# A change to a kernel

A Trainium2 kernel in raw Bass. Each change is traced through the code before it is run; then its result is given, and at the end why.

## The inputs

The reference program's inputs, by name, type and shape:

~~~text
L0_attn_x: float32 [1, 4096, 256]
L0_attn_w_q: float32 [256, 256]
L0_attn_w_k: float32 [256, 256]
L0_attn_w_v: float32 [256, 256]
L0_attn_w_o: float32 [256, 256]
L0_ffn_w_gate: float32 [704, 256]
L0_ffn_w_up: float32 [704, 256]
L0_ffn_w_down: float32 [256, 704]
~~~

## The kernel

This version passes the check below.

~~~python
from contextlib import ExitStack
import concourse.bass as bass
from concourse import mybir
F32 = mybir.dt.float32
BF16 = mybir.dt.bfloat16
U32 = mybir.dt.uint32
ALU = mybir.AluOpType
ACT = mybir.ActivationFunctionType
AX = mybir.AxisListType
P = 128
TOK = 4096
E = 256
KE = E // P
NT = TOK // P
HEADS = 16
HD = E // HEADS
INNER = 704
BLOCK = 16
XB = E // BLOCK
HB = INNER // BLOCK
HALF = INNER // 2
KI = 6
LAST = INNER - 5 * P
EPS = 1e-5
NP = 3
Q_RUNS = [(0, 0, 3), (3, 0, 2), (5, 0, 1)]
K_RUNS = [(0, 0, 1), (1, 0, 1), (2, 0, 1), (3, 1, 1), (4, 1, 1), (5, 2, 1)]
ROWS = HD * 6
SHIFT = 2
QB = 512
NQB = TOK // QB
QT = QB // P
KT = TOK // P
UNITS = HEADS * NQB
VW = 32
EXPONENT = 0x7F800000
MAGIC = 1.5 * 2.0 ** 22
NUDGE = 1.0 - 2.0 ** -22
def wait(engine, sem, value):
    if not isinstance(value, int) or value > 0:
        engine.wait_ge(sem, value)
def blocks(ap):
    return ap.rearrange("p (b k) -> p b k", k=BLOCK)
class Quant:
    STEPS = 7
    def __init__(self, src, n, amax, scale, inv, t, e, step, base, sem_free=None, free=0):
        self.src, self.n, self.amax, self.scale, self.inv = src, n, amax, scale, inv
        self.t, self.e, self.step, self.base = t, e, step, base
        self.sem_free, self.free = sem_free, free
    def spread(self, ap):
        return ap.unsqueeze(2).to_broadcast([ap.shape[0], self.n, BLOCK])
def quantise(v, *quants):
    for k in range(Quant.STEPS):
        for q in quants:
            if k:
                v.wait_ge(q.step, q.base + k)
            if k == 0:
                ins = v.tensor_reduce(q.amax, blocks(q.src), AX.X, ALU.max, apply_absolute_value=True)
            elif k == 1:
                wait(v, q.sem_free, q.free)
                ins = v.tensor_scalar(q.scale, q.amax, 1.0 / 6.0, 1e-12, ALU.mult, ALU.max)
            elif k == 2:
                ins = v.reciprocal(q.inv, q.scale)
            elif k == 3:
                ins = v.scalar_tensor_tensor(blocks(q.t), blocks(q.src), NUDGE, q.spread(q.inv),
                                             ALU.mult, ALU.mult)
            elif k == 4:
                ins = v.tensor_scalar(q.e.bitcast(U32), q.t.bitcast(U32), EXPONENT, None, ALU.bitwise_and)
            elif k == 5:
                ins = v.tensor_scalar(q.e, q.e, 1.0, MAGIC, ALU.max, ALU.mult)
            else:
                ins = v.tensor_tensor(q.t, q.t, q.e, ALU.add)
            ins.then_inc(q.step, 1)
def scaled_codes(g, dst, codes, q, code_sem, code_count, done):
    g.wait_ge(q.step, q.base + Quant.STEPS)
    g.tensor_tensor(codes, q.t, q.e, ALU.subtract).then_inc(code_sem, 1)
    g.wait_ge(code_sem, code_count)
    g.tensor_tensor(blocks(dst), blocks(codes), q.spread(q.scale), ALU.mult).then_inc(done, 1)
class Layout:
    pass
def memory(nc, ctx):
    m = Layout()
    def sb(name, shape, dt=F32):
        return ctx.enter_context(nc.sbuf_tensor(name, shape, dt))
    m.x = sb("x", [P, NT, E])
    m.ident = sb("ident", [P, P])
    m.w_gu = sb("w_gu", [P, KE, 2 * INNER])
    m.w_dn = sb("w_dn", [P, KI, E])
    m.v = sb("v", [P, KT, HEADS, HD])
    m.w_qkv = sb("w_qkv", [P, KE, 3 * E])
    m.w_o = sb("w_o", [P, KE, E])
    m.cos, m.sin = sb("cos", [P, NT, HD]), sb("sin", [P, NT, HD])
    m.y = sb("y", [P, UNITS, QT, HD])
    m.stats = sb("stats", [P, NT, 6])
    m.mean = sb("mean", [P, NT, 2])
    m.rstd = sb("rstd", [P, NT])
    return m
def prepare(nc, m, w_gu, w_down, x_in, ident_in, wqkv, cos_in, sin_in, wo):
    with ExitStack() as ctx:
        def sb(name, shape, dt=F32):
            return ctx.enter_context(nc.sbuf_tensor(name, shape, dt))
        GU = 2 * INNER // P
        gu = sb("wp_gu", [P, GU, E])
        dn = sb("wp_dn", [P, KE, INNER])
        gu_t, gu_e, gu_codes = (sb("wp_gu_" + n, [P, GU, E]) for n in ("t", "e", "codes"))
        dn_t, dn_e, dn_codes = (sb("wp_dn_" + n, [P, KE, INNER]) for n in ("t", "e", "codes"))
        gu_amax, gu_scale, gu_inv = (sb("wp_gu_" + n, [P, GU, XB]) for n in ("amax", "scale", "inv"))
        dn_amax, dn_scale, dn_inv = (sb("wp_dn_" + n, [P, KE, HB]) for n in ("amax", "scale", "inv"))
        ps = ctx.enter_context(nc.psum_tensor("wp_ps", [P, 4, 4 * P], F32))
        CUTS = [(0, 4), (4, 8), (8, GU)]
        PIECES = len(CUTS) + 1
        s_load = [ctx.enter_context(nc.semaphore(f"wp_load{i}")) for i in range(PIECES)]
        s_step = [ctx.enter_context(nc.semaphore(f"wp_step{i}")) for i in range(PIECES)]
        XC = 4
        s_x = [ctx.enter_context(nc.semaphore(f"wp_x{i}")) for i in range(XC)]
        s_ident = ctx.enter_context(nc.semaphore("wp_ident"))
        s_later = ctx.enter_context(nc.semaphore("wp_later"))
        s_code = ctx.enter_context(nc.semaphore("wp_code"))
        s_quant = ctx.enter_context(nc.semaphore("wp_quant"))
        s_turn = ctx.enter_context(nc.semaphore("wp_turn"))
        s_copy = ctx.enter_context(nc.semaphore("wp_copy"))
        block = ctx.enter_context(nc.Block())
        def flat(ap):
            return ap.rearrange("p g k -> p (g k)")
        def part(i, gu_buffer, dn_buffer):
            return flat(gu_buffer[:, CUTS[i][0]:CUTS[i][1], :] if i < len(CUTS) else dn_buffer[:])
        def quantisation(i):
            w = part(i, gu, dn)
            return Quant(w, w.shape[1] // BLOCK, part(i, gu_amax, dn_amax), part(i, gu_scale, dn_scale),
                         part(i, gu_inv, dn_inv), part(i, gu_t, dn_t), part(i, gu_e, dn_e), s_step[i], 0)
        banks = []
        for i, (lo, hi) in enumerate(CUTS):
            for k in range(KE):
                banks.append((i, [(gu[:, g, k * P:(k + 1) * P], P) for g in range(lo, hi)],
                              m.w_gu[:, k, lo * P:hi * P]))
        for c in range(0, KI - 2, 2):
            banks.append((PIECES - 1, [(dn[:, o, d * P:(d + 1) * P], P) for d in (c, c + 1) for o in range(KE)],
                          m.w_dn[:, c:c + 2, :].rearrange("p c n -> p (c n)")))
        for c in range(KI - 2, KI):
            n = P if c < KI - 1 else LAST
            banks.append((PIECES - 1, [(dn[:, o, c * P:c * P + n], n) for o in range(KE)],
                          m.w_dn[0:n, c, :]))
        @block.sync
        def _(sp):
            rows = w_gu.rearrange("(g p) k -> p g k", p=P)
            for i, (lo, hi) in enumerate(CUTS):
                sp.dma_start(gu[:, lo:hi, :], rows[:, lo:hi, :]).then_inc(s_load[i], 16)
            sp.dma_start(dn[:], w_down.rearrange("(g p) k -> p g k", p=P)).then_inc(s_load[-1], 16)
            sp.dma_start(m.ident[:], ident_in).then_inc(s_ident, 16)
            tiles = x_in.rearrange("(t p) k -> p t k", p=P)
            for i in range(XC):
                lo, hi = NT // XC * i, NT // XC * (i + 1)
                sp.dma_start(m.x[:, lo:hi, :], tiles[:, lo:hi, :]).then_inc(s_x[i], 16)
            sp.dma_start(m.w_qkv[:], wqkv.rearrange("(k p) n -> p k n", p=P)).then_inc(s_later, 16)
            sp.dma_start(m.w_o[:], wo.rearrange("(k p) n -> p k n", p=P)).then_inc(s_later, 16)
            sp.dma_start(m.cos[:], cos_in).then_inc(s_later, 16)
            sp.dma_start(m.sin[:], sin_in).then_inc(s_later, 16)
            sp.wait_ge(s_later, 64)
        @block.vector
        def _(v):
            for i in range(0, PIECES, 2):
                v.wait_ge(s_load[i], 16)
                v.wait_ge(s_load[i + 1], 16)
                quantise(v, quantisation(i), quantisation(i + 1))
            for n in range(NT):
                if n % (NT // XC) == 0:
                    v.wait_ge(s_x[n // (NT // XC)], 16)
                v.bn_stats(m.stats[:, n, :], m.x[:, n, :])
        @block.gpsimd
        def _(g):
            for i in range(PIECES):
                scaled_codes(g, part(i, gu, dn), part(i, gu_codes, dn_codes), quantisation(i),
                             s_code, i + 1, s_quant)
        @block.tensor
        def _(pe):
            pe.wait_ge(s_ident, 16)
            for n, (i, sources, _) in enumerate(banks):
                pe.wait_ge(s_quant, i + 1)
                if n >= 4:
                    pe.wait_ge(s_copy, n - 3)
                for j, (src, rows) in enumerate(sources):
                    mm = pe.transpose(ps[0:rows, n % 4, j * P:(j + 1) * P], src, m.ident[:])
                mm.then_inc(s_turn, 1)
        @block.scalar
        def _(a):
            for n, (_, sources, dst) in enumerate(banks):
                a.wait_ge(s_turn, n + 1)
                a.copy(dst, ps[0:sources[0][1], n % 4, 0:len(sources) * P]).then_inc(s_copy, 1)
def layernorm_stats(nc, m, name):
    with ExitStack() as ctx:
        root = ctx.enter_context(nc.sbuf_tensor(name + "_root", [P, NT], F32))
        s_step = ctx.enter_context(nc.semaphore(name + "_step"))
        s_var = ctx.enter_context(nc.semaphore(name + "_var"))
        s_root = ctx.enter_context(nc.semaphore(name + "_root"))
        block = ctx.enter_context(nc.Block())
        @block.vector
        def _(v):
            for t in range(NT):
                v.bn_aggr(m.mean[:, t, :], m.stats[:, t, :]).then_inc(s_step, 1)
            v.wait_ge(s_step, NT)
            v.tensor_scalar(root[:], m.mean[:, :, 1], EPS, None, ALU.add).then_inc(s_var, 1)
            v.wait_ge(s_root, 1)
            v.reciprocal(m.rstd[:], root[:]).then_inc(s_step, 1)
        @block.scalar
        def _(a):
            a.wait_ge(s_var, 1)
            a.activation(root[:], root[:], ACT.Sqrt).then_inc(s_root, 1)
def ffn(nc, m, name, out=None):
    with ExitStack() as ctx:
        def sb(n, shape, dt=F32):
            return ctx.enter_context(nc.sbuf_tensor(f"{name}_{n}", shape, dt))
        def sem(n):
            return ctx.enter_context(nc.semaphore(f"{name}_{n}"))
        xn = sb("xn", [P, E])
        x_t, x_e, x_r, x_q = (sb(n, [P, E]) for n in ("x_t", "x_e", "x_r", "x_q"))
        x_amax, x_inv = sb("x_amax", [P, XB]), sb("x_inv", [P, XB])
        x_scale = sb("x_scale", [P, XB])
        x_turned = sb("x_turned", [P, KE, P])
        silu = sb("silu", [P, INNER])
        h = sb("h", [P, INNER])
        h_t, h_e, h_r, h_q = (sb(n, [P, INNER]) for n in ("h_t", "h_e", "h_r", "h_q"))
        h_amax, h_inv = sb("h_amax", [P, HB]), sb("h_inv", [P, HB])
        h_scale = sb("h_scale", [P, HB])
        h_turned = sb("h_turned", [P, KI, P])
        ps_x = ctx.enter_context(nc.psum_tensor(name + "_ps_x", [P, 512], F32))
        ps_gu = ctx.enter_context(nc.psum_tensor(name + "_ps_gu", [P, 4, 512], F32))
        ps_h = ctx.enter_context(nc.psum_tensor(name + "_ps_h", [P, 2, 512], F32))
        ps_d = ctx.enter_context(nc.psum_tensor(name + "_ps_d", [P, 512], F32))
        s_x_step, s_h_step, s_xn = sem("x_step"), sem("h_step"), sem("xn")
        s_x_codes, s_x_quant, s_x_turn, s_x_copy = (sem("x_" + n) for n in ("codes", "quant", "turn", "copy"))
        s_gate, s_up, s_silu, s_h = sem("gate"), sem("up"), sem("silu"), sem("h")
        s_h_codes, s_h_quant, s_h_turn, s_h_copy = (sem("h_" + n) for n in ("codes", "quant", "turn", "copy"))
        s_down, s_added, s_out = sem("down"), sem("added"), sem("out")
        block = ctx.enter_context(nc.Block())
        gate = ps_gu[:, 0:2, 0:HALF]
        up = ps_gu[:, 2:4, 0:HALF]
        def x_quantisation(i):
            return Quant(xn[:], XB, x_amax[:], x_scale[:], x_inv[:], x_t[:], x_e[:],
                         s_x_step, Quant.STEPS * i, s_x_quant, i)
        def h_quantisation(i):
            return Quant(h[:], HB, h_amax[:], h_scale[:], h_inv[:], h_t[:], h_e[:],
                         s_h_step, Quant.STEPS * i, s_h_quant, i)
        @block.vector
        def _(v):
            def normalise(i):
                v.tensor_scalar(xn[:], m.x[:, i, :], m.mean[:, i, 0:1], m.rstd[:, bass.ds(i, 1)],
                                ALU.subtract, ALU.mult).then_inc(s_xn, 1)
            def x_codes(i):
                v.wait_ge(s_xn, i + 1)
                return x_quantisation(i)
            def hidden(i):
                v.wait_ge(s_silu, i + 1)
                v.wait_ge(s_up, i + 1)
                v.tensor_tensor(h[:].rearrange("p (a b) -> p a b", a=2), up,
                                silu[:].rearrange("p (a b) -> p a b", a=2), ALU.mult).then_inc(s_h, 1)
            def h_codes(i):
                v.wait_ge(s_h, i + 1)
                return h_quantisation(i)
            def add(i):
                v.wait_ge(s_down, i + 1)
                v.scalar_tensor_tensor(m.x[:, i, :], ps_d[:, 0:E], 0.5, m.x[:, i, :],
                                       ALU.mult, ALU.add).then_inc(s_added, 1)
                if out is None:
                    v.wait_ge(s_added, i + 1)
                    v.bn_stats(m.stats[:, i, :], m.x[:, i, :])
            for i in range(2):
                normalise(i)
                quantise(v, x_codes(i))
            normalise(2)
            hidden(0)
            quantise(v, x_codes(2), h_codes(0))
            normalise(3)
            hidden(1)
            quantise(v, x_codes(3), h_codes(1))
            normalise(4)
            with v.Fori(2, NT - 3) as i:
                hidden(i)
                quantise(v, x_codes(i + 2), h_codes(i))
                add(i - 2)
                normalise(i + 3)
            for i in range(NT - 3, NT):
                hidden(i)
                if i == NT - 3:
                    quantise(v, x_codes(i + 2), h_codes(i))
                else:
                    quantise(v, h_codes(i))
                add(i - 2)
            add(NT - 2)
            add(NT - 1)
        @block.gpsimd
        def _(g):
            def x_quant(i):
                wait(g, s_x_turn, i)
                scaled_codes(g, x_q[:], x_r[:], x_quantisation(i), s_x_codes, i + 1, s_x_quant)
            def h_quant(i):
                wait(g, s_h_turn, i)
                scaled_codes(g, h_q[:], h_r[:], h_quantisation(i), s_h_codes, i + 1, s_h_quant)
            x_quant(0)
            x_quant(1)
            with g.Fori(2, NT) as i:
                x_quant(i)
                h_quant(i - 2)
            h_quant(NT - 2)
            h_quant(NT - 1)
        @block.tensor
        def _(pe):
            def turn_x(i):
                pe.wait_ge(s_x_quant, i + 1)
                wait(pe, s_x_copy, i)
                for k in range(KE):
                    mm = pe.transpose(ps_x[:, k * P:(k + 1) * P], x_q[:, k * P:(k + 1) * P], m.ident[:])
                mm.then_inc(s_x_turn, 1)
            def product(c):
                for k in range(KE):
                    mm = pe.matmul(ps_gu[:, c, 0:HALF], x_turned[:, k, :],
                                   m.w_gu[:, k, c * HALF:(c + 1) * HALF], start=(k == 0), stop=(k == KE - 1))
                return mm
            def gate_product(i):
                pe.wait_ge(s_x_copy, i + 1)
                wait(pe, s_silu, i)
                product(0)
                product(1).then_inc(s_gate, 1)
            def up_product(i):
                wait(pe, s_h, i)
                product(2)
                product(3).then_inc(s_up, 1)
            def turn_h(i):
                pe.wait_ge(s_h_quant, i + 1)
                wait(pe, s_h_copy, i)
                for c in range(KI):
                    n = P if c < KI - 1 else LAST
                    mm = pe.transpose(ps_h[0:n, c // 4, (c % 4) * P:(c % 4 + 1) * P],
                                      h_q[:, c * P:c * P + n], m.ident[:])
                mm.then_inc(s_h_turn, 1)
            def down(i):
                pe.wait_ge(s_h_copy, i + 1)
                wait(pe, s_added, i)
                for c in range(KI):
                    n = P if c < KI - 1 else LAST
                    mm = pe.matmul(ps_d[:, 0:E], h_turned[0:n, c, :], m.w_dn[0:n, c, :],
                                   start=(c == 0), stop=(c == KI - 1))
                mm.then_inc(s_down, 1)
            turn_x(0)
            for i in range(2):
                gate_product(i)
                up_product(i)
                turn_x(i + 1)
            with pe.Fori(2, NT - 1) as i:
                gate_product(i)
                turn_h(i - 2)
                up_product(i)
                turn_x(i + 1)
                down(i - 2)
            gate_product(NT - 1)
            turn_h(NT - 3)
            up_product(NT - 1)
            down(NT - 3)
            for i in (NT - 2, NT - 1):
                turn_h(i)
                down(i)
        @block.scalar
        def _(a):
            def copy_x(i):
                a.wait_ge(s_x_turn, i + 1)
                wait(a, s_up, i)
                a.copy(x_turned[:].rearrange("p k q -> p (k q)"), ps_x[:, 0:E]).then_inc(s_x_copy, 1)
            def silu_gate(i):
                a.wait_ge(s_gate, i + 1)
                wait(a, s_h, i)
                a.activation(silu[:].rearrange("p (a b) -> p a b", a=2), gate, ACT.Silu).then_inc(s_silu, 1)
            def copy_h(i):
                a.wait_ge(s_h_turn, i + 1)
                wait(a, s_down, i)
                a.copy(h_turned[:, 0:4, :].rearrange("p k q -> p (k q)"), ps_h[:, 0, :])
                a.copy(h_turned[:, 4, :], ps_h[:, 1, 0:P])
                a.copy(h_turned[0:LAST, 5, :], ps_h[0:LAST, 1, P:2 * P]).then_inc(s_h_copy, 1)
            copy_x(0)
            for i in range(2):
                silu_gate(i)
                copy_x(i + 1)
            with a.Fori(2, NT - 1) as i:
                copy_h(i - 2)
                silu_gate(i)
                copy_x(i + 1)
            copy_h(NT - 3)
            silu_gate(NT - 1)
            copy_h(NT - 2)
            copy_h(NT - 1)
        if out is not None:
            @block.sync
            def _(sp):
                with sp.Fori(0, NT) as i:
                    sp.wait_ge(s_added, i + 1)
                    sp.dma_start(out[i, :, :], m.x[:, i, :]).then_inc(s_out, 16)
                sp.wait_ge(s_out, 16 * NT)
def project(nc, m, q_parts, k_parts):
    with ExitStack() as ctx:
        def sb(n, shape, dt=F32):
            return ctx.enter_context(nc.sbuf_tensor("pj_" + n, shape, dt))
        def sem(n):
            return ctx.enter_context(nc.semaphore("pj_" + n))
        G = E // P
        J = 2 * G
        w, cos, sin = m.w_qkv, m.cos, m.sin
        xn = sb("xn", [P, QT, E])
        x_turned = sb("x_turned", [P, QT, KE, P])
        straight, crossed, rot = (sb(n, [P, 2, 2 * E]) for n in ("straight", "crossed", "rot"))
        rest = sb("rest", [P, J, QB])
        parts = sb("parts", [P, J, NP, QB], BF16)
        ps_x = ctx.enter_context(nc.psum_tensor("pj_ps_x", [P, 512], F32))
        ps_v = ctx.enter_context(nc.psum_tensor("pj_ps_v", [P, 512], F32))
        ps_qk = ctx.enter_context(nc.psum_tensor("pj_ps_qk", [P, 2, 2 * E], F32))
        ps_job = ctx.enter_context(nc.psum_tensor("pj_ps_job", [P, J, QB], F32))
        s_norm, s_turn, s_copy, s_qkv, s_vcopy = (
            sem(n) for n in ("norm", "turn", "copy", "qkv", "vcopy"))
        s_prod, s_rot, s_rturn, s_p0, s_rest, s_p1, s_p2 = (
            sem(n) for n in ("prod", "rot", "rturn", "p0", "rest", "p1", "p2"))
        s_put = [sem(f"put{j}") for j in range(J)]
        block = ctx.enter_context(nc.Block())
        def heads(ap):
            return ap.rearrange("p (h d) -> p h d", d=HD)
        def pairs(ap, which):
            return ap.rearrange("p (h i two) -> p h i two", two=2, i=HD // 2)[:, :, :, which]
        @block.sync
        def _(sp):
            with sp.Fori(0, NQB) as c:
                for j in range(J):
                    sp.wait_ge(s_p2, J * c + j + 1)
                    dst = (q_parts, k_parts)[j // G]
                    sp.dma_start(dst[c, j % G], parts[:, j, :, :]).then_inc(s_put[j], 16)
            for j in range(J):
                sp.wait_ge(s_put[j], 16 * NQB)
        @block.tensor
        def _(pe):
            def turn_x(n, t):
                pe.wait_ge(s_norm, n + 1)
                wait(pe, s_copy, n)
                for k in range(KE):
                    mm = pe.transpose(ps_x[:, k * P:(k + 1) * P], xn[:, t, k * P:(k + 1) * P], m.ident[:])
                mm.then_inc(s_turn, 1)
            def qkv(n, t):
                pe.wait_ge(s_copy, n + 1)
                wait(pe, s_prod, n - 1)
                wait(pe, s_vcopy, n)
                for k in range(KE):
                    pe.matmul(ps_qk[:, t % 2, :], x_turned[:, t, k, :], w[:, k, 0:2 * E],
                              start=(k == 0), stop=(k == KE - 1))
                for k in range(KE):
                    mm = pe.matmul(ps_v[:, 0:E], x_turned[:, t, k, :], w[:, k, 2 * E:3 * E],
                                   start=(k == 0), stop=(k == KE - 1))
                mm.then_inc(s_qkv, 1)
            def turn_rot(n, t, c):
                pe.wait_ge(s_rot, n + 1)
                if t == 0:
                    wait(pe, s_rest, J * c)
                for j in range(J):
                    mm = pe.transpose(ps_job[:, j, t * P:(t + 1) * P], rot[:, t % 2, j * P:(j + 1) * P],
                                      m.ident[:])
                mm.then_inc(s_rturn, 1)
            def chunk(c, first=False, last=False):
                for t in range(QT):
                    n = QT * c + t
                    qkv(n, t)
                    if not (last and t == QT - 1):
                        turn_x(n + 1, (t + 1) % QT)
                    if not (first and t == 0):
                        turn_rot(n - 1, (t - 1) % QT, c if t else c - 1)
            turn_x(0, 0)
            chunk(0, first=True)
            with pe.Fori(1, NQB - 1) as c:
                chunk(c)
            chunk(NQB - 1, last=True)
            turn_rot(NT - 1, QT - 1, NQB - 1)
        @block.vector
        def _(v):
            def normalise(n, t):
                wait(v, s_turn, n - QT + 1)
                v.tensor_scalar(xn[:, t, :], m.x[:, n, :], m.mean[:, n, 0:1], m.rstd[:, bass.ds(n, 1)],
                                ALU.subtract, ALU.mult).then_inc(s_norm, 1)
            def rotate(n, t):
                b = t % 2
                v.wait_ge(s_qkv, n + 1)
                wait(v, s_rot, n - 1)
                v.tensor_tensor(heads(straight[:, b, :]), heads(ps_qk[:, b, :]),
                                cos[:, n, :].unsqueeze(1).to_broadcast([P, 2 * HEADS, HD]), ALU.mult)
                for d in range(2):
                    ins = v.tensor_tensor(pairs(crossed[:, b, :], d), pairs(ps_qk[:, b, :], 1 - d),
                                          sin[:, n, d * (HD // 2):(d + 1) * (HD // 2)].unsqueeze(1)
                                          .to_broadcast([P, 2 * HEADS, HD // 2]), ALU.mult)
                ins.then_inc(s_prod, 1)
            def rests(c):
                for j in range(J):
                    v.wait_ge(s_p0, J * c + j + 1)
                    v.tensor_tensor(rest[:, j, :], ps_job[:, j, :], parts[:, j, 0, :],
                                    ALU.subtract).then_inc(s_rest, 1)
            def chunk(c, first=False, last=False):
                for t in range(QT):
                    n = QT * c + t
                    if not (last and t >= QT - 2):
                        normalise(n + 2, (t + 2) % QT)
                    rotate(n, t)
                    if t == 0 and not first:
                        rests(c - 1)
            for n in range(2):
                normalise(n, n)
            chunk(0, first=True)
            with v.Fori(1, NQB - 1) as c:
                chunk(c)
            chunk(NQB - 1, last=True)
            rests(NQB - 1)
        @block.gpsimd
        def _(g):
            def add(n, t):
                b = t % 2
                g.wait_ge(s_prod, n + 1)
                wait(g, s_rturn, n - 1)
                g.tensor_tensor(rot[:, b, :], straight[:, b, :], crossed[:, b, :], ALU.add).then_inc(s_rot, 1)
            def third(c, j):
                g.wait_ge(s_p1, J * c + j + 1)
                g.tensor_tensor(parts[:, j, 2, :], rest[:, j, :], parts[:, j, 1, :],
                                ALU.subtract).then_inc(s_p2, 1)
            def chunk(c, first=False):
                for t in range(QT):
                    add(QT * c + t, t)
                    if not first:
                        if t in (1, 2):
                            third(c - 1, 2 * t - 2)
                            third(c - 1, 2 * t - 1)
            chunk(0, first=True)
            with g.Fori(1, NQB) as c:
                chunk(c)
            for j in range(J):
                third(NQB - 1, j)
        @block.scalar
        def _(a):
            def copy_x(n, t):
                a.wait_ge(s_turn, n + 1)
                wait(a, s_qkv, n - QT + 1)
                a.copy(x_turned[:, t, :, :].rearrange("p k q -> p (k q)"), ps_x[:, 0:E]).then_inc(s_copy, 1)
            def copy_v(n):
                a.wait_ge(s_qkv, n + 1)
                a.copy(m.v[:, n, :, :].rearrange("p h d -> p (h d)"), ps_v[:, 0:E]).then_inc(s_vcopy, 1)
            def first_part(c, j):
                if j == 0:
                    a.wait_ge(s_rturn, QT * (c + 1))
                wait(a, s_put[j], 16 * c)
                a.copy(parts[:, j, 0, :], ps_job[:, j, :]).then_inc(s_p0, 1)
            def second_part(c, j):
                a.wait_ge(s_rest, J * c + j + 1)
                a.copy(parts[:, j, 1, :], rest[:, j, :]).then_inc(s_p1, 1)
            def chunk(c, first=False, last=False):
                for t in range(QT):
                    n = QT * c + t
                    if not (last and t == QT - 1):
                        copy_x(n + 1, (t + 1) % QT)
                    copy_v(n)
                    if not first:
                        if t == 0:
                            for j in range(J):
                                first_part(c - 1, j)
                        elif t < 3:
                            second_part(c - 1, 2 * t - 2)
                            second_part(c - 1, 2 * t - 1)
            copy_x(0, 0)
            chunk(0, first=True)
            with a.Fori(1, NQB - 1) as c:
                chunk(c)
            chunk(NQB - 1, last=True)
            for j in range(J):
                first_part(NQB - 1, j)
            for j in range(J):
                second_part(NQB - 1, j)
def attend(nc, m, q_parts, k_parts):
    with ExitStack() as ctx:
        def sb(n, shape, dt=F32):
            return ctx.enter_context(nc.sbuf_tensor("at_" + n, shape, dt))
        def sem(n):
            return ctx.enter_context(nc.semaphore("at_" + n))
        keys = sb("keys", [P, 2, TOK], BF16)
        q_max = sb("q_max", [P, 2, QB], BF16)
        q_exp = sb("q_exp", [P, 2, QB], BF16)
        vh = sb("vh", [P, 2, KT, VW])
        probs = sb("probs", [P, 8, QB])
        maxes = sb("maxes", [P, 2, QT, 4])
        neg = sb("neg", [P, QT])
        shift = sb("shift", [P, 32], BF16)
        shift_t = sb("shift_t", [P, 2, 32], BF16)
        sums = sb("sums", [P, QB])
        total = sb("total", [P, QT, HD + 1])
        inv = sb("inv", [P, QT])
        warm = sb("warm", [P, 1])
        ps_max = ctx.enter_context(nc.psum_tensor("at_ps_max", [P, 2, 1024], F32))
        ps_exp = ctx.enter_context(nc.psum_tensor("at_ps_exp", [P, 3, 512], F32))
        ps_sum = ctx.enter_context(nc.psum_tensor("at_ps_sum", [P, 512], F32))
        s_init = sem("init")
        s_keys = [sem("keys0"), sem("keys1")]
        s_q_max = [sem("q_max0"), sem("q_max1")]
        s_q_exp = [sem("q_exp0"), sem("q_exp1")]
        s_scored, s_reduced = sem("scored"), sem("reduced")
        s_neg, s_parts, s_shift = (sem(n) for n in ("neg", "parts", "shift"))
        s_shifted = sem("shifted")
        s_exp = sem("exp")
        s_weighted = sem("weighted")
        s_total, s_inv = sem("total"), sem("inv")
        s_sums, s_turned, s_y = sem("sums"), sem("turned"), sem("y")
        s_vh, s_vh_one = sem("vh"), sem("vh_one")
        block = ctx.enter_context(nc.Block())
        Q_LOADS = 16 * len(Q_RUNS)
        Q_EXP_LOADS = Q_LOADS + 16 * 4
        K_LOADS = 16 * len(K_RUNS)
        PAIRS = 16
        GROUPS = KT // 4
        EXP_BANK = (0, 1, 0, 2)
        TURN = 4
        COPY = PAIRS - 3
        def max_slot(u, pair, slot):
            if isinstance(u, int) and u < 2:
                return pair % 2
            return (slot + pair + (pair >= TURN)) % 2
        def sum_slot(slot):
            return (slot + TURN) % 2
        @block.sync
        def _(sp):
            def load_keys(h, slot):
                for row, first, n in K_RUNS:
                    sp.dma_start(keys[row * HD:(row + n) * HD, slot, :],
                                 k_parts[h, first:first + n, :, :]).then_inc(s_keys[slot], 16)
            def load_q(buffer, sems, h, j, slot):
                for row, first, n in Q_RUNS:
                    sp.dma_start(buffer[row * HD:(row + n) * HD, slot, :],
                                 q_parts[h + j // NQB, j % NQB, first:first + n, :, :]).then_inc(sems[slot], 16)
            def put_shift(u, slot):
                sp.wait_ge(s_shift, u + 1)
                for b in range(4):
                    sp.dma_start(q_exp[ROWS:ROWS + SHIFT, slot, :]
                                 .rearrange("s (i q) -> s i q", i=QT)[:, :, 32 * b:32 * b + 32],
                                 shift_t[32 * b:32 * b + SHIFT * QT, slot, :]).then_inc(s_q_exp[slot], 16)
            def step(h, j, slot, last=False):
                u = NQB * h + j
                r = j % 2
                if j == 1 and not last:
                    wait(sp, s_shifted, KT * NQB * h)
                    load_keys(h + 1, 1 - slot)
                if not (last and j >= NQB - 3):
                    sp.wait_ge(s_scored, PAIRS * (u + 2))
                    load_q(q_max, s_q_max, h, j + 3, (r + 1) % 2)
                if not (last and j == NQB - 1):
                    wait(sp, s_shifted, KT * u)
                    load_q(q_exp, s_q_exp, h, j + 1, (r + 1) % 2)
                    put_shift(u + 1, (r + 1) % 2)
            load_keys(0, 0)
            for u in range(2):
                load_q(q_max, s_q_max, 0, u, u)
            sp.wait_ge(s_scored, PAIRS)
            load_q(q_max, s_q_max, 0, 2, 0)
            load_q(q_exp, s_q_exp, 0, 0, 0)
            put_shift(0, 0)
            for j in range(NQB):
                step(0, j, 0)
            with sp.Fori(0, HEADS // 2 - 1) as pair:
                for slot in (1, 0):
                    for j in range(NQB):
                        step(2 * pair + 2 - slot, j, slot)
            for j in range(NQB):
                step(HEADS - 1, j, 1, last=True)
        @block.gpsimd
        def _(g):
            g.memset(sums[:], 0.0).then_inc(s_sums, 1)
            for slot in range(2):
                g.memset(vh[:, slot, :, HD:HD + 1], 1.0).then_inc(s_vh_one, 1)
                g.memset(vh[:, slot, :, HD + 1:VW], 0.0).then_inc(s_vh_one, 1)
            for slot in range(2):
                g.tensor_copy(vh[:, slot, :, 0:HD], m.v[:, :, slot, :]).then_inc(s_vh, 1)
            def split(u):
                g.wait_ge(s_neg, 2 * u + 2)
                g.tensor_tensor(shift[:, QT:2 * QT], neg[:], shift[:, 0:QT], ALU.subtract).then_inc(s_parts, 1)
            def copy_v(h, slot):
                g.wait_ge(s_weighted, GROUPS * NQB * (h - 1))
                g.tensor_copy(vh[:, slot, :, 0:HD], m.v[:, :, h, :]).then_inc(s_vh, 1)
            for u in range(NQB + 4):
                split(u)
            with g.Fori(1, HEADS // 2 - 1) as pair:
                for slot in range(2):
                    copy_v(2 * pair + slot, slot)
                    for j in range(NQB):
                        split(NQB * (2 * pair - 1 + slot) + 4 + j)
            for slot in range(2):
                copy_v(HEADS - 2 + slot, slot)
                for u in range(NQB * (HEADS - 3 + slot) + 4, NQB * (HEADS - 2 + slot) + 4):
                    split(u)
            for u in range(UNITS - NQB + 4, UNITS):
                split(u)
        @block.tensor
        def _(pe):
            def score(u, n, slot, key_slot):
                i, c = n // 8, n % 8
                pair = n // 2
                if n % 2 == 0:
                    first = isinstance(u, int) and u < 2
                    if pair == TURN + 1 and not first:
                        pe.wait_ge(s_total, u)
                    else:
                        wait(pe, s_reduced, PAIRS * u + pair - (0 if pair == TURN and not first else 1))
                mm = pe.matmul(ps_max[:, max_slot(u, pair, slot), (n % 2) * 512:(n % 2 + 1) * 512],
                               q_max[0:ROWS, slot, i * P:(i + 1) * P],
                               keys[0:ROWS, key_slot, c * 512:(c + 1) * 512], start=True, stop=True)
                if n % 2:
                    mm.then_inc(s_scored, 1)
            def shifted(u, t, slot, key_slot):
                wait(pe, s_exp, KT * u + t + (1, -1)[t % 2])
                pe.matmul(ps_exp[:, EXP_BANK[t % 4], :], keys[0:ROWS + SHIFT, key_slot, t * P:(t + 1) * P],
                          q_exp[0:ROWS + SHIFT, slot, :], start=True, stop=True).then_inc(s_shifted, 1)
            def weigh(u, g, vslot):
                pe.wait_ge(s_exp, KT * u + 4 * g + 4 + 2)
                if g == 0:
                    pe.wait_ge(s_sums, u + 1)
                for q in range(4):
                    t = 4 * g + q
                    mm = pe.matmul(ps_sum[32 * q:32 * q + VW, :], vh[:, vslot, t, :], probs[:, t % 8, :],
                                   start=(g == 0), stop=(g == GROUPS - 1), tile_position=(0, 32 * q))
                mm.then_inc(s_weighted, 1)
            def finish(u, slot, reduced):
                pe.wait_ge(s_sums, u + 2)
                pe.wait_ge(s_total, u + 2)
                pe.wait_ge(s_reduced, reduced)
                for i in range(QT):
                    mm = pe.transpose(ps_max[:, slot, i * P:(i + 1) * P], sums[:, i * P:(i + 1) * P], m.ident[:])
                mm.then_inc(s_turned, 1)
            def begin(u, r, k, uses, before=None, k_before=None):
                pe.wait_ge(s_q_exp[r], Q_EXP_LOADS * (uses + 1))
                for q in range(4):
                    shifted(u, q, r, k)
                    if q == 1 and before is not None:
                        weigh(before, GROUPS - 1, k_before)
            def step(h, u, r, k, half, uses, tail=None):
                score_k = k if tail is None else 1 - k
                score_keys = half + 1 if tail is None else half + 1 + k
                pe.wait_ge(s_vh, h + 1)
                pe.wait_ge(s_q_max[r], Q_LOADS * (uses + 2))
                pe.wait_ge(s_keys[score_k], K_LOADS * score_keys)
                for g in range(1, GROUPS + 1):
                    if g < GROUPS:
                        for q in range(4):
                            shifted(u, 4 * g + q, r, k)
                            if q == 1:
                                weigh(u, g - 1, k)
                                if 2 * (g - 1) == TURN:
                                    finish(u - 1, sum_slot(r), PAIRS * (u + 2) + TURN - 1)
                    else:
                        begin(u + 1, 1 - r, 1 - k if tail == 1 else k, uses + r, u, k)
                    for n in range(4):
                        score(u + 2, 4 * (g - 1) + n, r, score_k)
            def last_step(u, r, k, uses, more):
                for g in range(1, GROUPS):
                    for q in range(4):
                        shifted(u, 4 * g + q, r, k)
                        if q == 1:
                            weigh(u, g - 1, k)
                    if 2 * g == TURN:
                        finish(u - 1, sum_slot(r), PAIRS * UNITS)
                if more:
                    begin(u + 1, 1 - r, k, uses + r, u, k)
                else:
                    weigh(u, GROUPS - 1, k)
                    finish(u, sum_slot(1 - r), PAIRS * UNITS)
            pe.wait_ge(s_keys[0], K_LOADS)
            for u in range(2):
                pe.wait_ge(s_q_max[u], Q_LOADS)
                for n in range(2 * PAIRS):
                    score(u, n, u, 0)
            pe.wait_ge(s_init, 2)
            pe.wait_ge(s_vh_one, 4)
            begin(0, 0, 0, 0)
            def head(h, k, half, last=False):
                with pe.Fori(0, NQB // 2 - 1) as j:
                    for r in range(2):
                        step(h, NQB * h + 2 * j + r, r, k, half, (NQB // 2) * h + j)
                for r in range(2):
                    u, uses = NQB * h + NQB - 2 + r, (NQB // 2) * h + NQB // 2 - 1
                    if last:
                        last_step(u, r, k, uses, more=(r == 0))
                    else:
                        step(h, u, r, k, half, uses, tail=r)
            with pe.Fori(0, HEADS // 2 - 1) as half:
                for k in range(2):
                    head(2 * half + k, k, half)
            half = HEADS // 2 - 1
            head(2 * half, 0, half)
            head(2 * half + 1, 1, half, last=True)
        @block.scalar
        def _(a):
            a.activation(warm[:], m.ident[:, 0:1], ACT.Exp).then_inc(s_exp, 2)
            def unit(u):
                for t in range(KT):
                    a.wait_ge(s_shifted, KT * u + t + 1)
                    if t % 4 == 0:
                        wait(a, s_weighted, GROUPS * u + t // 4 - 1)
                    a.activation(probs[:, t % 8, :], ps_exp[:, EXP_BANK[t % 4], :], ACT.Exp, scale=0.25).then_inc(s_exp, 1)
            unit(0)
            with a.Fori(1, UNITS) as u:
                unit(u)
        @block.vector
        def _(v):
            v.memset(inv[:], 0.0).then_inc(s_total, 2)
            v.memset(shift[:], 0.0).then_inc(s_init, 1)
            v.memset(keys[ROWS:P, :, :], 1.0).then_inc(s_init, 1)
            v.wait_ge(s_init, 2)
            def transposed_shift(u, slot, before):
                v.wait_ge(s_parts, u + 1)
                wait(v, s_q_exp[slot], Q_EXP_LOADS * before)
                v.transpose(shift_t[:, slot, :], shift[:]).then_inc(s_shift, 1)
            def copy_sums(u):
                v.wait_ge(s_weighted, GROUPS * (u + 1))
                v.wait_ge(s_turned, u + 1)
                v.tensor_copy(sums[:], ps_sum[:]).then_inc(s_sums, 1)
            def add_groups(u, slot):
                v.wait_ge(s_turned, u + 2)
                wait(v, s_y, u)
                v.tensor_reduce(total[:], ps_max[:, slot, 0:512]
                                .rearrange("p (i g d) -> p i d g", i=QT, g=4)[:, :, 0:HD + 1, :],
                                AX.X, ALU.add).then_inc(s_total, 1)
            def invert(u):
                v.wait_ge(s_total, u + 3)
                v.reciprocal(inv[:], total[:, :, HD]).then_inc(s_inv, 1)
            def divide(u):
                v.wait_ge(s_inv, u + 1)
                v.tensor_tensor(m.y[:, u, :, :], total[:, :, 0:HD],
                                inv[:].unsqueeze(2).to_broadcast([P, QT, HD]), ALU.mult).then_inc(s_y, 1)
            def negate(u, slot):
                v.wait_ge(s_reduced, PAIRS * (u + 1))
                wait(v, s_shift, u)
                v.tensor_reduce(neg[:], maxes[:, slot, :, :], AX.X, ALU.max, negate=True).then_inc(s_neg, 1)
                v.tensor_reduce(shift[:, 0:QT], maxes[:, slot, :, :], AX.X, ALU.max, negate=True).then_inc(s_neg, 1)
            def maximum(u, slot, pair, done=None):
                more = not isinstance(u, int) or u > 0
                for n in range(PAIRS):
                    v.wait_ge(s_scored, PAIRS * u + n + 1)
                    v.tensor_reduce(maxes[:, slot, n // 4, n % 4:n % 4 + 1], ps_max[:, max_slot(u, n, slot), :],
                                    AX.X, ALU.max).then_inc(s_reduced, 1)
                    if n == TURN + 1 and more:
                        negate(u - 1, 1 - slot)
                    if n == TURN + 3 and more:
                        transposed_shift(u - 1, 1 - slot, pair + slot - 1)
                    if done is not None:
                        if n == TURN - 1:
                            add_groups(done, sum_slot(slot))
                        if n == TURN + 5:
                            invert(done)
                        if n == TURN + 7:
                            divide(done)
                    if n == COPY and (not isinstance(u, int) or u > 1):
                        copy_sums(u - 2)
            maximum(0, 0, 0)
            maximum(1, 1, 0)
            maximum(2, 0, 1)
            maximum(3, 1, 1, 0)
            with v.Fori(2, UNITS // 2) as pair:
                for r in range(2):
                    maximum(2 * pair + r, r, pair, 2 * pair + r - 3)
            negate(UNITS - 1, 1)
            transposed_shift(UNITS - 1, 1, UNITS // 2 - 1)
            for u, slot in ((UNITS - 3, 0), (UNITS - 2, 1), (UNITS - 1, 0)):
                if u > UNITS - 3:
                    copy_sums(u)
                add_groups(u, sum_slot(slot))
                invert(u)
                divide(u)
def add_attention(nc, m):
    with ExitStack() as ctx:
        def sb(n, shape, dt=F32):
            return ctx.enter_context(nc.sbuf_tensor("wo_" + n, shape, dt))
        def sem(n):
            return ctx.enter_context(nc.semaphore("wo_" + n))
        w = m.w_o
        tile = sb("tile", [P, QT, HEADS, HD])
        turned = sb("turned", [P, QT, KE * P])
        ps_t = ctx.enter_context(nc.psum_tensor("wo_ps_t", [P, QT, 512], F32))
        ps_o = ctx.enter_context(nc.psum_tensor("wo_ps_o", [P, QT, 512], F32))
        s_tile, s_turn, s_copy, s_out, s_add = (sem(n) for n in ("tile", "turn", "copy", "out", "add"))
        block = ctx.enter_context(nc.Block())
        y = m.y[:].rearrange("p (h c) i d -> p h c i d", c=NQB)
        @block.tensor
        def _(pe):
            def chunk(c):
                for i in range(QT):
                    n = QT * c + i
                    pe.wait_ge(s_tile, n + 1)
                    wait(pe, s_copy, n - QT + 1)
                    for k in range(KE):
                        mm = pe.transpose(ps_t[:, i, k * P:(k + 1) * P],
                                          tile[:, i, :, :].rearrange("p h d -> p (h d)")[:, k * P:(k + 1) * P],
                                          m.ident[:])
                    mm.then_inc(s_turn, 1)
                for i in range(QT):
                    n = QT * c + i
                    pe.wait_ge(s_copy, n + 1)
                    wait(pe, s_add, n - QT + 1)
                    for k in range(KE):
                        mm = pe.matmul(ps_o[:, i, 0:E], turned[:, i, k * P:(k + 1) * P], w[:, k, :],
                                       start=(k == 0), stop=(k == KE - 1))
                    mm.then_inc(s_out, 1)
            chunk(0)
            with pe.Fori(1, NQB) as c:
                chunk(c)
        @block.scalar
        def _(a):
            def chunk(c):
                for i in range(QT):
                    n = QT * c + i
                    a.wait_ge(s_turn, n + 1)
                    wait(a, s_out, n - QT + 1)
                    a.copy(turned[:, i, :], ps_t[:, i, 0:E]).then_inc(s_copy, 1)
            chunk(0)
            with a.Fori(1, NQB) as c:
                chunk(c)
        @block.gpsimd
        def _(g):
            def chunk(c):
                for i in range(QT):
                    n = QT * c + i
                    wait(g, s_turn, n - QT + 1)
                    g.tensor_copy(tile[:, i, :, :], y[:, :, c, i, :]).then_inc(s_tile, 1)
            chunk(0)
            with g.Fori(1, NQB) as c:
                chunk(c)
        @block.vector
        def _(v):
            def chunk(c):
                for i in range(QT):
                    n = QT * c + i
                    v.wait_ge(s_out, n + 1)
                    v.tensor_tensor(m.x[:, n, :], ps_o[:, i, 0:E], m.x[:, n, :], ALU.add).then_inc(s_add, 1)
                    v.wait_ge(s_add, n + 1)
                    v.bn_stats(m.stats[:, n, :], m.x[:, n, :])
            with v.Fori(0, NQB) as c:
                chunk(c)
def macaron(nc, x, w_gu, w_down, wqkv, wo, cos, sin, ident, out):
    q_parts = nc.dram_tensor("q_parts", [NP, E, TOK], BF16).ap()
    k_parts = nc.dram_tensor("k_parts", [NP, E, TOK], BF16).ap()
    with ExitStack() as ctx:
        m = memory(nc, ctx)
        prepare(nc, m, w_gu, w_down, x, ident, wqkv, cos, sin, wo)
        layernorm_stats(nc, m, "ln1")
        ffn(nc, m, "ffn1")
        layernorm_stats(nc, m, "ln2")
        project(nc, m, *(a.rearrange("n (g d) (c q) -> c g d n q", d=P, q=QB)
                                         for a in (q_parts, k_parts)))
        attend(nc, m, q_parts.rearrange("n (h d) (c q) -> h c n d q", d=HD, q=QB),
               k_parts.rearrange("n (h d) q -> h n d q", d=HD))
        add_attention(nc, m)
        layernorm_stats(nc, m, "ln3")
        ffn(nc, m, "ffn2", out.rearrange("(t p) k -> t p k", p=P))
def kernel(**inputs):
    import numpy as np
    import concourse.bacc as bacc
    from concourse.bass_utils import run_bass_kernel_spmd
    def w(name):
        return np.asarray(inputs["L0_" + name])
    angles = np.power(np.float32(10000.0), np.float32(2.0) * np.arange(HD // 2, dtype=np.float32) / np.float32(HD))
    theta = np.arange(TOK, dtype=np.float32)[:, None] * angles[None, :]
    cos = np.repeat(np.cos(theta), 2, axis=1).reshape(NT, P, HD).transpose(1, 0, 2)
    sin = np.concatenate([-np.sin(theta), np.sin(theta)], axis=1).reshape(NT, P, HD).transpose(1, 0, 2)
    arrays = {
        "x": w("attn_x").reshape(TOK, E),
        "w_gu": np.concatenate([w("ffn_w_gate"), w("ffn_w_up")]), "w_down": w("ffn_w_down"),
        "wqkv": np.concatenate([w("attn_w_q").T, w("attn_w_k").T, w("attn_w_v").T], axis=1),
        "wo": w("attn_w_o").T,
        "cos": cos, "sin": sin, "ident": np.eye(P, dtype=np.float32),
    }
    arrays = {n: np.ascontiguousarray(a) for n, a in arrays.items()}
    nc = bacc.Bacc("TRN2", target_bir_lowering=False, num_devices=1)
    args = {n: nc.dram_tensor("in_" + n, a.shape, mybir.dt.from_np(a.dtype), kind="ExternalInput").ap()
            for n, a in arrays.items()}
    out = nc.dram_tensor("out", (TOK, E), F32, kind="ExternalOutput").ap()
    macaron(nc, out=out, **args)
    r = run_bass_kernel_spmd(nc, [{"in_" + n: a for n, a in arrays.items()}], core_ids=[0])
    return r.results[0]["out"].reshape(1, TOK, E)
~~~

## The check

Each version is built for the chip and then run in the instruction-level simulator with its race detector on. The run must end, and the outputs must be finite and agree with the reference within bounds. A version can fail by a data race, a semaphore race, a deadlock, NaN or inf, wrong values, a read of memory that it has not written, or a refusal by the build. The simulator fills memory that was never written with NaN and refuses most reads of bytes that still belong to an earlier tile.

## Change 1, to the kernel above

~~~diff
--- before.py
+++ after.py
@@ -90,6 +90,8 @@
     m.w_qkv = sb("w_qkv", [P, KE, 3 * E])
     m.w_o = sb("w_o", [P, KE, E])
     m.cos, m.sin = sb("cos", [P, NT, HD]), sb("sin", [P, NT, HD])
+    m.keys = sb("keys", [P, 2, TOK], BF16)
+    m.vh = sb("vh", [P, 2, KT, VW])
     m.y = sb("y", [P, UNITS, QT, HD])
     m.stats = sb("stats", [P, NT, 6])
     m.mean = sb("mean", [P, NT, 2])
@@ -102,8 +104,8 @@
         GU = 2 * INNER // P
         gu = sb("wp_gu", [P, GU, E])
         dn = sb("wp_dn", [P, KE, INNER])
-        gu_t, gu_e, gu_codes = (sb("wp_gu_" + n, [P, GU, E]) for n in ("t", "e", "codes"))
-        dn_t, dn_e, dn_codes = (sb("wp_dn_" + n, [P, KE, INNER]) for n in ("t", "e", "codes"))
+        gu_t, gu_e = (sb("wp_gu_" + n, [P, GU, E]) for n in ("t", "e"))
+        dn_t, dn_e = (sb("wp_dn_" + n, [P, KE, INNER]) for n in ("t", "e"))
         gu_amax, gu_scale, gu_inv = (sb("wp_gu_" + n, [P, GU, XB]) for n in ("amax", "scale", "inv"))
         dn_amax, dn_scale, dn_inv = (sb("wp_dn_" + n, [P, KE, HB]) for n in ("amax", "scale", "inv"))
         ps = ctx.enter_context(nc.psum_tensor("wp_ps", [P, 4, 4 * P], F32))
@@ -115,6 +117,7 @@
         s_x = [ctx.enter_context(nc.semaphore(f"wp_x{i}")) for i in range(XC)]
         s_ident = ctx.enter_context(nc.semaphore("wp_ident"))
         s_later = ctx.enter_context(nc.semaphore("wp_later"))
+        s_ones = ctx.enter_context(nc.semaphore("wp_ones"))
         s_code = ctx.enter_context(nc.semaphore("wp_code"))
         s_quant = ctx.enter_context(nc.semaphore("wp_quant"))
         s_turn = ctx.enter_context(nc.semaphore("wp_turn"))
@@ -168,8 +171,12 @@
                 v.bn_stats(m.stats[:, n, :], m.x[:, n, :])
         @block.gpsimd
         def _(g):
+            g.memset(m.keys[ROWS:P, :, :], 1.0).then_inc(s_ones, 1)
+            g.wait_ge(s_ones, 1)
+            g.memset(m.vh[:, :, :, HD:HD + 1], 1.0)
+            g.memset(m.vh[:, :, :, HD + 1:VW], 0.0)
             for i in range(PIECES):
-                scaled_codes(g, part(i, gu, dn), part(i, gu_codes, dn_codes), quantisation(i),
+                scaled_codes(g, part(i, gu, dn), part(i, gu_t, dn_t), quantisation(i),
                              s_code, i + 1, s_quant)
         @block.tensor
         def _(pe):
@@ -441,10 +448,10 @@
             def qkv(n, t):
                 pe.wait_ge(s_copy, n + 1)
                 wait(pe, s_prod, n - 1)
-                wait(pe, s_vcopy, n)
                 for k in range(KE):
                     pe.matmul(ps_qk[:, t % 2, :], x_turned[:, t, k, :], w[:, k, 0:2 * E],
                               start=(k == 0), stop=(k == KE - 1))
+                wait(pe, s_vcopy, n)
                 for k in range(KE):
                     mm = pe.matmul(ps_v[:, 0:E], x_turned[:, t, k, :], w[:, k, 2 * E:3 * E],
                                    start=(k == 0), stop=(k == KE - 1))
@@ -576,10 +583,9 @@
             return ctx.enter_context(nc.sbuf_tensor("at_" + n, shape, dt))
         def sem(n):
             return ctx.enter_context(nc.semaphore("at_" + n))
-        keys = sb("keys", [P, 2, TOK], BF16)
+        keys, vh = m.keys, m.vh
         q_max = sb("q_max", [P, 2, QB], BF16)
         q_exp = sb("q_exp", [P, 2, QB], BF16)
-        vh = sb("vh", [P, 2, KT, VW])
         probs = sb("probs", [P, 8, QB])
         maxes = sb("maxes", [P, 2, QT, 4])
         neg = sb("neg", [P, QT])
@@ -603,7 +609,7 @@
         s_weighted = sem("weighted")
         s_total, s_inv = sem("total"), sem("inv")
         s_sums, s_turned, s_y = sem("sums"), sem("turned"), sem("y")
-        s_vh, s_vh_one = sem("vh"), sem("vh_one")
+        s_vh = sem("vh")
         block = ctx.enter_context(nc.Block())
         Q_LOADS = 16 * len(Q_RUNS)
         Q_EXP_LOADS = Q_LOADS + 16 * 4
@@ -666,9 +672,6 @@
         @block.gpsimd
         def _(g):
             g.memset(sums[:], 0.0).then_inc(s_sums, 1)
-            for slot in range(2):
-                g.memset(vh[:, slot, :, HD:HD + 1], 1.0).then_inc(s_vh_one, 1)
-                g.memset(vh[:, slot, :, HD + 1:VW], 0.0).then_inc(s_vh_one, 1)
             for slot in range(2):
                 g.tensor_copy(vh[:, slot, :, 0:HD], m.v[:, :, slot, :]).then_inc(s_vh, 1)
             def split(u):
@@ -768,8 +771,6 @@
                 pe.wait_ge(s_q_max[u], Q_LOADS)
                 for n in range(2 * PAIRS):
                     score(u, n, u, 0)
-            pe.wait_ge(s_init, 2)
-            pe.wait_ge(s_vh_one, 4)
             begin(0, 0, 0, 0)
             def head(h, k, half, last=False):
                 with pe.Fori(0, NQB // 2 - 1) as j:
@@ -803,8 +804,7 @@
         def _(v):
             v.memset(inv[:], 0.0).then_inc(s_total, 2)
             v.memset(shift[:], 0.0).then_inc(s_init, 1)
-            v.memset(keys[ROWS:P, :, :], 1.0).then_inc(s_init, 1)
-            v.wait_ge(s_init, 2)
+            v.wait_ge(s_init, 1)
             def transposed_shift(u, slot, before):
                 v.wait_ge(s_parts, u + 1)
                 wait(v, s_q_exp[slot], Q_EXP_LOADS * before)
~~~

### Trace

1. Hunks in order.
 - `memory`: adds `m.keys` [128,2,4096] BF16 and `m.vh` [128,2,32,32] F32, live for the whole kernel.
 - `prepare`: drops `gu_codes` and `dn_codes`, and adds semaphore `wp_ones`.
 - `prepare` gpsimd: memsets keys rows 96 to 127 and `vh` columns 16 to 31; `scaled_codes` now gets `part(i, gu_t, dn_t)` as codes.
 - `project` `qkv`: `wait(pe, s_vcopy, n)` moves from before the `ps_qk` matmuls to after them.
 - `attend`: takes `keys, vh` from `m`, drops `s_vh_one`, the four `vh` memsets, the keys memset on Vector and two PE waits; Vector waits `s_init` for 1.

2. Space: does `prepare` still fit? Bytes per partition of the persistent set:
 - x 32768, ident 512, w_gu 11264, w_dn 6144, v 32768, w_qkv 6144, w_o 2048, cos and sin 4096, y 32768, stats 768, mean 256, rstd 128. These sum to 129664.
 - keys adds 2·4096·2 = 16384 and vh adds 2·32·32·4 = 8192, giving 154240.
 - `prepare` adds three gu buffers (gu, t, e) of 11·256·4 = 11264, so 33792; three dn buffers of 5632, so 16896; three gu statistics of 704, so 2112; three dn statistics of 352, so 1056. That is 53856.
 - The total is 208096. The Trainium skill gives 224 KiB less a 16 KiB descriptor scratch, about 208 KiB or 212992 bytes. The room left is about 4,700 bytes. All sizes are multiples of 32, so padding to that grain adds nothing. With both codes buffers kept it would have been 224992, so their removal is what makes room.

3. Space in the other phases. `project` needs xn 4096, x_turned 4096, three rotation buffers 12288, rest 8192 and parts 12288, together 40960; 154240 + 40960 = 195200. `ffn` adds under 28 KiB. `attend` holds keys and vh once, as before, only under `m`. All are below the `prepare` peak.

4. In-place codes: can `t` be overwritten while Vector still needs it? `scaled_codes` starts with `g.wait_ge(q.step, q.base + Quant.STEPS)`, so 7 steps of that piece have completed, the last being `v.tensor_tensor(q.t, q.t, q.e, ALU.add)`. Then `g.tensor_tensor(codes, q.t, q.e, ALU.subtract)` writes the same addresses that it reads, element for element and in the same partitions. Pieces 0, 1 and 2 use gu_t rows 0–3, 4–7 and 8–10, and piece 3 uses dn_t, so Vector's later `quantise` of pieces 2 and 3 writes other bytes.

5. Do the codes reach the second operation complete? For piece 0, `s_code` becomes 1 after the subtract and `g.wait_ge(code_sem, code_count)` waits for 1; piece 3 waits for 4. The result goes to `gu` or `dn`, as before, and the transposes read those under `s_quant`. The arithmetic (t+e)−e is the same, so the values do not change.

6. New memsets: are the operands legal and their bytes right? `m.keys[ROWS:P, :, :]` starts at partition 96 and covers 32 partitions in SBUF, and the skill lists memset for GpSimd. The vh slices have unit partition step; slot stride 1024 and tile stride 32 keep them within a row. HD is 16 and VW is 32: column 16 gets 1.0 and columns 17 to 31 get 0.0 in both slots, exactly what the four removed memsets wrote.

7. Neighbours on the same queue: `g.wait_ge(s_ones, 1)` follows its own increment, so it cannot stall. The three memsets write disjoint regions, and the following `scaled_codes` touches none of them, so no hazard exists between neighbouring Pool instructions. The memsets only delay the first piece; nothing waits the other way.

8. The two vh memsets have no increment. Who orders them before PE's `weigh`? They lie in `prepare`'s block, and `attend` is several blocks later. The end of `nc.Block()` is not printed, yet the printed code needs it to order completed writes: only SP waits for `s_later`, and PE reads `w_qkv` in `project`. The same boundary covers the memsets. Moreover, Pool instructions with increments follow them on the same queue, and the skill calls each Q7 core strict FIFO.

9. Does anything write the constant bytes between `prepare` and `attend`? keys and vh are allocated in the outer context, so no phase buffer shares their addresses. In `attend`, `load_keys` writes rows 0 to 95 (K_RUNS rows 0 to 5 of 16), and `copy_v` writes columns 0 to 15. Rows 96 to 127 of keys and columns 16 to 31 of vh keep their memset values.

10. Removed PE waits. `pe.wait_ge(s_init, 2)` guarded keys rows 96 and 97 for `shifted`; they are now written three phases earlier or more. It also counted the `shift` memset, which PE never reads; q_exp rows 96 and 97 come by DMA under `s_q_exp`, after `put_shift` waits `s_shift`. `s_vh_one` guarded vh's constant columns, now early too. Columns 0 to 15 are still guarded by `pe.wait_ge(s_vh, h + 1)` at the top of `step`: 1 for head 0, 2 for head 1, before any `weigh`. `begin(0, 0, 0, 0)` reads only keys and q_exp, with `before` None.

11. Vector's `v.wait_ge(s_init, 1)`: only the `shift` memset now increments `s_init`, so 1 is the exact total. No other wait on 2 remains in the printed code. The `inv` memset still raises `s_total` by 2 and is untouched, so `score`'s `s_total` wait and `add_groups`' counts hold.

12. Moved `s_vcopy`: did it protect `ps_qk` or x_turned? At n = 0, `s_prod` waits −1 and `s_vcopy` waits 0, both skipped. At n = 1, the qk matmuls go to bank 1, never used before, and `s_vcopy` ≥ 1 is awaited before `ps_v` is overwritten. At n = 2, bank 0 is rewritten after `s_prod` ≥ 1, the last of the three reads by `rotate(0)`; the earlier two carry no increment but precede it on Vector's strict FIFO. At n = 17, bank 1 waits `s_prod` ≥ 16, which is `rotate(15)` done. At n = 31, the waits are `s_prod` ≥ 30 and `s_vcopy` ≥ 31.

13. x_turned[:, t] is read after `s_copy` ≥ n+1 and rewritten only after `s_qkv` ≥ n−QT+1 in `copy_x`'s own numbering, an increment on the last v matmul, which follows the qk matmuls in order. Does ScalarE reading `ps_v` collide with PE writing `ps_qk`? They are separate tensors of whole banks (2048 bytes for `ps_v`, two banks for `ps_qk`), so the collision rule by bank is not touched. Could the new order deadlock? `copy_v(n-1)` needs only `s_qkv` ≥ n, already posted by `qkv(n-1)`; nothing in ScalarE's path needs `qkv(n)` first.

14. Names: `gu_codes`, `dn_codes` and `s_vh_one` have no reader left; `keys` and `vh` resolve to the `m` tensors with the same shapes and dtypes. One semaphore more in `prepare`, one fewer in `attend`.

15. Weighing: no step left a fault. The tightest point is the about 4,700 bytes spare in `prepare`, followed by the unincremented vh memsets, whose riskiest read is `weigh`; the block boundary that already orders the weight copies closes it, with `pe.wait_ge(s_vh, h + 1)` behind Pool's own queue as support. The forecast is a pass.

Verdict before the run: it passes the check (chance of passing: 91 in 100).

### Result

The version passed the check.

## Why change 1 passed

A near version failed with a data race:

~~~text
RaceCondition: Serialization hazard (Pool instruction with Q7 core 0 writing SBUF partitions 96-111 then Pool instruction with Q7 core 6 writing SBUF partitions 96-111): the earlier instruction is Pool instruction #5 and engine Pool is only synchronized with Pool instructions through #4 when the current instruction issues; two Q7 cores both reading, or both writing, the same 16 SBUF partitions at the same time can corrupt data and hang the Pool engine (seen on trn2 hardware). Make the Pool engine wait for the earlier instruction's completion before it issues the current one.
Earlier instruction:
[cut]
~~~

From that version to this one:

~~~diff
--- before.py
+++ after.py
@@ -118,4 +118,5 @@
         s_ident = ctx.enter_context(nc.semaphore("wp_ident"))
         s_later = ctx.enter_context(nc.semaphore("wp_later"))
+        s_ones = ctx.enter_context(nc.semaphore("wp_ones"))
         s_code = ctx.enter_context(nc.semaphore("wp_code"))
         s_quant = ctx.enter_context(nc.semaphore("wp_quant"))
@@ -171,5 +172,6 @@
         @block.gpsimd
         def _(g):
-            g.memset(m.keys[ROWS:P, :, :], 1.0)
+            g.memset(m.keys[ROWS:P, :, :], 1.0).then_inc(s_ones, 1)
+            g.wait_ge(s_ones, 1)
             g.memset(m.vh[:, :, :, HD:HD + 1], 1.0)
             g.memset(m.vh[:, :, :, HD + 1:VW], 0.0)
~~~

The easiest place to break is the start of the Pool queue in `prepare`. `g.memset(m.keys[ROWS:P, :, :], 1.0)` starts at partition 96, and cores count from the operand's start partition, so core 0 writes partitions 96-111. `g.memset(m.vh[:, :, :, HD:HD + 1], 1.0)` starts at partition 0, so core 6 writes 96-111. The bytes differ, but the message gives the rule: two Q7 cores both reading, or both writing, the same 16 partitions at the same time is a hazard, and Pool must wait for the earlier instruction. The skill's GPSIMD page agrees that consecutive Pool instructions are no barrier between cores.

`.then_inc(s_ones, 1)` and `g.wait_ge(s_ones, 1)` close it. The near version differs only in lacking these and the semaphore, and it was refused for core 0 then core 6 on 96-111. The message's pair is likely these two memsets, since the instruction listing is cut. The second `vh` memset and the `scaled_codes` operands start at partition 0, so their cores match.

In the kernel before the change, Vector did the keys memset, and the `vh` memsets on Pool started at partition 0.

Elsewhere, `prepare` needs 208096 bytes of about 212,800, and the moved `s_vcopy` wait still precedes the `ps_v` matmuls.

The trace in hindsight. The pass was reached without the main risk. Step 7 is false: "The three memsets write disjoint regions" is true, but "so no hazard exists between neighbouring Pool instructions" does not follow. Partitions 96-111 go to core 0 in the keys memset and to core 6 in the first `vh` memset; only `g.wait_ge(s_ones, 1)` separates them. The step noted merely that this wait "cannot stall". Step 15 consequently named the wrong riskiest access, `weigh`.

The space sums of steps 2 and 3 and the counts of steps 10 to 13 recount correctly. Step 8 rested on the unprinted end of `nc.Block()`; the pass agrees with its reading for the simulator. The pass also settles that `prepare`'s 208096 bytes fit. A run of this version on a chip: not run.

To carry over. When a memset that starts at a nonzero partition is moved to GpSimd, work out which Q7 core serves each 16 partitions in it and in its Pool neighbours. If the cores differ, look for a completion wait between them, even where the bytes are disjoint.
